# Reordered tail of a fused decoder layer: weight transposes, output projection, feed-forward down projection, and the VectorE/ScalarE row split

A Trainium2 kernel in raw Bass, reviewed for correctness before it was run.

## The reference

~~~python
import numpy as np
import jax
import jax.numpy as jnp
def _softmax(x, axis=-1):
    return jax.nn.softmax(x, axis=axis)
def _gelu(x):
    return jax.nn.gelu(x, approximate=True)
def _silu(x):
    return jax.nn.silu(x)
def _sigmoid(x):
    return jax.nn.sigmoid(x)
def _layernorm(x, axis=-1, eps=1e-05):
    m = jnp.mean(x, axis=axis, keepdims=True)
    v = jnp.var(x, axis=axis, keepdims=True)
    return (x - m) / jnp.sqrt(v + eps)
def _scatter_add(tgt, idx, src, axis=0):
    return tgt.at[idx].add(src)
def _segment_sum(src, seg, n):
    return jax.ops.segment_sum(src, seg, n)
kernel_name = 'mk_decoder_postln_d1_seqx_r8_d9b96c'
def setup_inputs(seed: int=0):
    np.random.seed(seed)
    _w = jnp.asarray
    def _rec_inputs():
        import jax
        import jax.numpy as jnp
        _rk = jax.random.key(seed)
        x = 0.0003765 + 1 * jax.random.normal(jax.random.fold_in(_rk, 1), (1, 1024, 128), jnp.float32)
        _lenS = 1024 - jax.random.randint(jax.random.fold_in(_rk, 7), (1,), 0, max(1, 1024 // 4) + 1, jnp.int32)
        _lenS2 = 6404 - jax.random.randint(jax.random.fold_in(_rk, 8), (1,), 0, max(1, 6404 // 4) + 1, jnp.int32)
        _ctx_1024P = jax.random.normal(jax.random.fold_in(_rk, 11), (1, 16, 128), jnp.float32)
        _ctx_1024c = jax.random.dirichlet(jax.random.fold_in(_rk, 511), 0.3 * jnp.ones((16,), jnp.float32), (1, 6404))
        _ctx_1024t = jnp.einsum('bsk,bkd->bsd', _ctx_1024c, _ctx_1024P)
        _ctx_1024t = _ctx_1024t * jax.lax.rsqrt(jnp.mean(jnp.square(_ctx_1024t)) + 1e-12) * 0.953939
        ctx_1024 = -0.000292821 + 1.00034 * (_ctx_1024t + 0.3 * jax.random.normal(jax.random.fold_in(_rk, 611), (1, 6404, 128), jnp.float32))
        return (x, ctx_1024)
    x, ctx_1024 = _rec_inputs()
    def _L0_attn_setup():
        import jax, jax.numpy as jnp
        import numpy as np
        B, T, D, R = (4, 256, 128, 32)
        key = jax.random.key(seed)
        kx, ku = jax.random.split(key)
        x = jax.random.normal(kx, (B, T, D), dtype=jnp.float32)
        U = jax.random.normal(ku, (D, R), dtype=jnp.float32) * 0.05
        return {'x': x, 'U': U}
    _L0_attn_all = _L0_attn_setup()
    _L0_attn_in = {k: v for k, v in _L0_attn_all.items() if k in ('U',)}
    del _L0_attn_all
    def _L0_xattn_setup():
        import jax, jax.numpy as jnp
        import numpy as np
        B, S, D, H = (2, 256, 128, 16)
        DEPTH = D // H
        def _split_heads(x):
            b, s, _ = x.shape
            return x.reshape(b, s, H, DEPTH).transpose(0, 2, 1, 3)
        key = jax.random.key(seed)
        ks = jax.random.split(key, 11)
        scale = 1.0 / np.sqrt(D)
        inp = {'v': jax.random.normal(ks[0], (B, S, D), jnp.float32), 'k': jax.random.normal(ks[1], (B, S, D), jnp.float32), 'q': jax.random.normal(ks[2], (B, S, D), jnp.float32), 'Wq': jax.random.normal(ks[3], (D, D), jnp.float32) * scale, 'bq': jnp.zeros((D,), jnp.float32), 'Wk': jax.random.normal(ks[4], (D, D), jnp.float32) * scale, 'bk': jnp.zeros((D,), jnp.float32), 'Wv': jax.random.normal(ks[5], (D, D), jnp.float32) * scale, 'bv': jnp.zeros((D,), jnp.float32), 'Wo': jax.random.normal(ks[6], (D, D), jnp.float32) * scale, 'bo': jnp.zeros((D,), jnp.float32)}
        return inp
    _L0_xattn_all = _L0_xattn_setup()
    _L0_xattn_in = {k: v for k, v in _L0_xattn_all.items() if k in ('Wq', 'bq', 'Wk', 'bk', 'Wv', 'bv', 'Wo', 'bo')}
    del _L0_xattn_all
    def _L0_ffn_setup():
        import jax, jax.numpy as jnp
        import numpy as np
        QMAX = 127.0
        def _ste_round(v):
            return v + jax.lax.stop_gradient(jnp.round(v) - v)
        def _act_fake_quant(x, clip_factor):
            scale = jax.nn.sigmoid(clip_factor) * jnp.max(jnp.abs(x)) / QMAX
            return jnp.clip(_ste_round(x / scale), -QMAX - 1.0, QMAX) * scale
        def _weight_fake_quant(w):
            scale = jnp.max(jnp.abs(w), axis=1, keepdims=True) / QMAX
            return jnp.clip(_ste_round(w / scale), -QMAX - 1.0, QMAX) * scale
        key = jax.random.key(seed)
        k1, k2, k3, k4 = jax.random.split(key, 4)
        B, S, H, I = (8, 1024, 128, 352)
        return {'x': jax.random.normal(k1, (B, S, H), dtype=jnp.float32), 'clip_x': jnp.full((1,), 4.0, dtype=jnp.float32), 'clip_down': jnp.full((1,), 4.0, dtype=jnp.float32), 'w_gate': jax.random.normal(k2, (I, H), dtype=jnp.float32) * 0.02, 'w_up': jax.random.normal(k3, (I, H), dtype=jnp.float32) * 0.02, 'w_down': jax.random.normal(k4, (H, I), dtype=jnp.float32) * 0.02}
    _L0_ffn_all = _L0_ffn_setup()
    _L0_ffn_in = {k: v for k, v in _L0_ffn_all.items() if k in ('clip_x', 'clip_down', 'w_gate', 'w_up', 'w_down')}
    del _L0_ffn_all
    return {'x': x, 'ctx_1024': ctx_1024, 'L0_attn_U': _L0_attn_in['U'], 'L0_xattn_Wq': _L0_xattn_in['Wq'], 'L0_xattn_bq': _L0_xattn_in['bq'], 'L0_xattn_Wk': _L0_xattn_in['Wk'], 'L0_xattn_bk': _L0_xattn_in['bk'], 'L0_xattn_Wv': _L0_xattn_in['Wv'], 'L0_xattn_bv': _L0_xattn_in['bv'], 'L0_xattn_Wo': _L0_xattn_in['Wo'], 'L0_xattn_bo': _L0_xattn_in['bo'], 'L0_ffn_clip_x': _L0_ffn_in['clip_x'], 'L0_ffn_clip_down': _L0_ffn_in['clip_down'], 'L0_ffn_w_gate': _L0_ffn_in['w_gate'], 'L0_ffn_w_up': _L0_ffn_in['w_up'], 'L0_ffn_w_down': _L0_ffn_in['w_down']}
def reference(x, ctx_1024, L0_attn_U, L0_xattn_Wq, L0_xattn_bq, L0_xattn_Wk, L0_xattn_bk, L0_xattn_Wv, L0_xattn_bv, L0_xattn_Wo, L0_xattn_bo, L0_ffn_clip_x, L0_ffn_clip_down, L0_ffn_w_gate, L0_ffn_w_up, L0_ffn_w_down):
    import jax
    import jax.numpy as jnp
    def _L0_attn_ref(x, U):
        import jax, jax.numpy as jnp
        import numpy as np
        B, T, D, R = (4, 256, 128, 32)
        y = jnp.einsum('btd,dr->btr', x, U)
        n = jnp.sum(y * y, axis=-1)
        cross = jnp.einsum('btr,bjr->btj', y, y)
        dist_sq = n[:, :, None] + n[:, None, :] - 2.0 * cross
        attn = jax.nn.softmax(-dist_sq, axis=-1)
        return jnp.einsum('btj,bjd->btd', attn, x)
    def _L0_xattn_ref(v, k, q, Wq, bq, Wk, bk, Wv, bv, Wo, bo):
        import jax, jax.numpy as jnp
        import numpy as np
        B, S, D, H = (2, 256, 128, 16)
        DEPTH = D // H
        def _split_heads(x):
            b, s, _ = x.shape
            return x.reshape(b, s, H, DEPTH).transpose(0, 2, 1, 3)
        qh = _split_heads(q @ Wq + bq)
        kh = _split_heads(k @ Wk + bk)
        vh = _split_heads(v @ Wv + bv)
        logits = jnp.einsum('bhsd,bhtd->bhst', qh, kh) / jnp.sqrt(jnp.asarray(DEPTH, qh.dtype))
        attn = jax.nn.softmax(logits, axis=-1)
        out = jnp.einsum('bhst,bhtd->bhsd', attn, vh)
        out = out.transpose(0, 2, 1, 3).reshape(out.shape[0], -1, D)
        return out @ Wo + bo
    def _L0_ffn_ref(x, clip_x, clip_down, w_gate, w_up, w_down):
        import jax, jax.numpy as jnp
        import numpy as np
        QMAX = 127.0
        def _ste_round(v):
            return v + jax.lax.stop_gradient(jnp.round(v) - v)
        def _act_fake_quant(x, clip_factor):
            scale = jax.nn.sigmoid(clip_factor) * jnp.max(jnp.abs(x)) / QMAX
            return jnp.clip(_ste_round(x / scale), -QMAX - 1.0, QMAX) * scale
        def _weight_fake_quant(w):
            scale = jnp.max(jnp.abs(w), axis=1, keepdims=True) / QMAX
            return jnp.clip(_ste_round(w / scale), -QMAX - 1.0, QMAX) * scale
        xq = _act_fake_quant(x, clip_x[0])
        gate = jnp.einsum('bsh,ih->bsi', xq, _weight_fake_quant(w_gate))
        up = jnp.einsum('bsh,ih->bsi', xq, _weight_fake_quant(w_up))
        h = _act_fake_quant(jax.nn.silu(gate) * up, clip_down[0])
        return jnp.einsum('bsi,hi->bsh', h, _weight_fake_quant(w_down))
    x = _layernorm(x + _L0_attn_ref(x, L0_attn_U), axis=-1)
    x = _layernorm(x + _L0_xattn_ref(ctx_1024, ctx_1024, x, L0_xattn_Wq, L0_xattn_bq, L0_xattn_Wk, L0_xattn_bk, L0_xattn_Wv, L0_xattn_bv, L0_xattn_Wo, L0_xattn_bo), axis=-1)
    x = _layernorm(x + _L0_ffn_ref(x, L0_ffn_clip_x, L0_ffn_clip_down, L0_ffn_w_gate, L0_ffn_w_up, L0_ffn_w_down), axis=-1)
    return x
_drawn_inputs = setup_inputs
def setup_inputs(seed=0):
    import zlib
    import numpy as np
    out = dict(_drawn_inputs(seed))
    spreads = {'L0_xattn_bq': (0.0, 0.361),
     'L0_xattn_bk': (0.0, 0.8),
     'L0_xattn_bv': (0.0, 0.1),
     'L0_xattn_bo': (0.0, 0.1)}
    factors = {'L0_attn_U': 8.0, 'L0_ffn_w_gate': 5.444, 'L0_ffn_w_up': 5.072, 'L0_ffn_w_down': 5.159}
    for name, (base, spread) in spreads.items():
        noise = np.random.default_rng([zlib.crc32(name.encode()), seed]).standard_normal(out[name].shape)
        drawn = base * np.exp(spread * noise) if base else spread * noise
        out[name] = jnp.asarray(drawn.astype(out[name].dtype))
    for name, factor in factors.items():
        out[name] = (out[name] * factor).astype(out[name].dtype)
    return out
~~~

## The kernel before

This version passed the check below.

Parts that the change does not touch are left out, as marked.

~~~python
from contextlib import ExitStack
import concourse.bass as bass
from concourse import mybir
F32 = mybir.dt.float32
BF16 = mybir.dt.bfloat16
I32 = mybir.dt.int32
ALU = mybir.AluOpType
ACT = mybir.ActivationFunctionType
AX = mybir.AxisListType
P = 128
D = 128
R = 32
T = 1024
TQ = T // P
HQ = 512
S = 6404
NT = -(-S // P)
LAST = S - (NT - 1) * P
CT = 3
NC = NT // CT
CK = CT * P
H = 16
DH = D // H
G = 4
NG = H // G
KR = 96
BU = 3
BPC = CT * G // BU
NP = 8
VPC = 4
AHEAD = 5
PHASES = NG * (T // HQ)
LAST_UNITS = (CT - 1) * G + 1
LAST_BPC = LAST_UNITS // BU
BPP = (NC - 1) * BPC + LAST_BPC
BLOCKS = PHASES * BPP
I = 352
IT = -(-I // P)
ISPANS = [(P, 0, 2), (I - 2 * P, 2, 3)]
EPS = 1e-5
QMAX = 127.0
ROUND = 1.5 * 2.0 ** 23
SCORE_LIMIT = 60.0
SCALE = float(DH) ** -0.5
assert NT == NC * CT and 2 * BPC == NP and NC % 4 == 1 and LAST <= P // G
assert LAST_UNITS % BU == 0 and LAST_BPC == 3 and BLOCKS % NP == 0
def decoder_layer(nc, x, ctx_in, U, Wq, bq, Wk, bk, Wv, bv, Wo, bo, clip_x, clip_down,
                  w_gate, w_up, w_down, out, score_limit=SCORE_LIMIT):
    stack = ExitStack()
    with stack:
        def sb(name, shape, dt=F32):
            return stack.enter_context(nc.sbuf_tensor(name, shape, dt))
        def sem(name):
            return stack.enter_context(nc.semaphore(name))
        k_parts_dram = nc.dram_tensor("k_parts_dram", [NC, 3, P, CK], BF16, kind="Internal")
        q_parts_dram = nc.dram_tensor("q_parts_dram", [2, 3, P, HQ], BF16, kind="Internal")
        shift_dram = nc.dram_tensor("shift_dram", [2, NG, 3, G, HQ], BF16, kind="Internal")
        ps = stack.enter_context(nc.psum_tensor("ps", [P, 8, 512], F32))
        ACC = [6, 7]
# ... lines 60 to 92 left out
        shift = sb("shift", [P, TQ])
        res = sb("res", [P, TQ, D])
        x1 = sb("x1", [P, TQ, D])
        x1_bo = sb("x1_bo", [P, TQ, D])
# ... lines 97 to 122 left out
        shift_parts = sb("shift_parts", [16, 3, P], BF16)
        w_gu = sb("w_gu", [P, 2, IT, D])
        w_dn = sb("w_dn", [P, I])
        w_gu_max = sb("w_gu_max", [P, 2, IT])
        w_gu_scale = sb("w_gu_scale", [P, 2, IT])
        w_gu_inv = sb("w_gu_inv", [P, 2, IT])
        w_dn_s = sb("w_dn_s", [P, 3])
        w_gu_q = sb("w_gu_q", [P, 2, IT, D], BF16)
        w_dn_q = sb("w_dn_q", [P, I], BF16)
        w_gu_t = sb("w_gu_t", [P, 2, I], BF16)
        w_dn_t = sb("w_dn_t", [P, IT, D], BF16)
        dn_diag = sb("dn_diag", [P, D])
        ones_sq = sb("ones_sq", [P, P])
        dn_bc = sb("dn_bc", [P, D])
        gmax = sb("gmax", [P, 8])
        gmax_row = sb("gmax_row", [1, 2])
        act_s = sb("act_s", [P, 8])
        gu_s = sb("gu_s", [P, 2, IT])
        xq_t = sb("xq_t", [P, T], BF16)
        probs_flat = probs.rearrange("p n u t -> p (n u t)")
        attn_e = probs_flat[:, (NP * BU * 512 - TQ * T):].rearrange("p (j t) -> p j t", j=TQ)
        kr = probs[:, 0].rearrange("p u t -> p (u t)").rearrange("p (k t) -> p k t", k=4)
        hq = k_parts.rearrange("p a b c -> p (a b c)")[:, 0:IT * T].rearrange("p (i t) -> p i t", i=IT)
        silu = attn_e[:, 0:IT, :]
        h_f = attn_e[:, IT:2 * IT, :]
        x2_t = attn_e[:, 2 * IT, :]
        x_loaded, u_loaded, w_loaded, ffn_w_loaded = (
            sem("x_loaded"), sem("u_loaded"), sem("w_loaded"), sem("ffn_w_loaded"))
# ... lines 151 to 172 left out
        g_turned, g_shift_step = sem("g_turned"), sem("g_shift_step")
        pe_tail, dve_tail, act_tail = sem("pe_tail"), sem("dve_tail"), sem("act_tail")
        out_written = sem("out_written")
        class Chain:
            def __init__(self, engine, semaphore):
# ... lines 178 to 182 left out
        x_rows = x.rearrange("a (p j) d -> (a p) j d", j=TQ)
        out_rows = out.rearrange("a (p j) d -> (a p) j d", j=TQ)
        ctx_flat = ctx_in.rearrange("a s d -> (a s) d")
        ctx_rows = ctx_flat[0:(NT - 1) * P, :].rearrange("(p j) d -> p j d", j=NT - 1)
# ... lines 187 to 190 left out
        def load_k(sp, slot, chunk, group, signal, counter, count):
# ... lines 192 to 194 left out
            for a in range(3):
                sp.dma_start(k_op[32 * a:32 * a + 24, slot, :, :].rearrange("p k t -> p (k t)"),
                             bass.AP(src.tensor, offsets[a], [[0, 3]] + [list(v) for v in src.ap])
                             ).then_inc(signal, 16)
        def load_q(sp, slot, half, group_rows, group, signal, counter=None, count=None):
            src = q_parts_dram[half, 0, group_rows, :].rearrange("(d k) t -> d (k t)", k=G)
            src = bass.AP(src.tensor, sp.snap(src.offset), [[P * HQ, 3]] + [list(v) for v in src.ap])
# ... lines 202 to 222 left out
        def general_shift_dve(dve):
            with dve.Fori(0, 2 * NG) as n:
                dve.memset(row_max[:], -3.0e38).then_inc(g_max_taken, 1)
                with dve.Fori(0, NC) as c:
                    for k in range(G):
                        dve.wait_ge(g_scores_done, n * (NC * G) + c * G + (k + 2))
                        dve.wait_ge(g_max_taken, n * (2 * NC * G + 1) + c * (2 * G) + (2 * k + 1))
                        dve.tensor_reduce(chunk_max[:, :, k], ps[:, 0:4, 0:CK], AX.X, ALU.max
                                          ).then_inc(g_max_taken, 1)
                        dve.wait_ge(g_max_taken, n * (2 * NC * G + 1) + c * (2 * G) + (2 * k + 2))
                        dve.tensor_tensor(row_max[:, :, k], row_max[:, :, k], chunk_max[:, :, k],
                                          ALU.max).then_inc(g_max_taken, 1)
                dve.wait_ge(g_turned, n + 2)
                dve.tensor_scalar(shift_f[:, 0, :], ps[0:16, 4, 0:P], -1.0, None, ALU.mult
                                  ).then_inc(g_shift_step, 1)
                dve.wait_ge(g_shift_step, 5 * n + 1)
# ... lines 239 to 265 left out
        def _(sp):
# ... lines 267 to 281 left out
            for w, n in ((w_gate, 0), (w_up, 1)):
                for rows, a, b in ISPANS:
                    sp.dma_start(w_gu[0:rows, n, a:b, :],
                                 w[a * P:a * P + rows * (b - a), :].rearrange("(k p) h -> p k h", p=rows)
# ... lines 286 to 339 left out
                    def load(slot, before, chunk, group):
                        load_k(sp, slot, chunk, slice(32 * group, 32 * group + 32), k_loaded[slot],
                               scores_done, before + AHEAD)
                    with sp.Fori(0, NC // 2) as r:
                        load(1 - even, f0 + r * (2 * BPC), r * 2 + 1, ph)
                        load(even, f0 + r * (2 * BPC) + BPC, r * 2 + 2, ph)
                    if ph < NG - 1:
                        load_q(sp, 1 - even, half, slice(32 * ph + 32, 32 * ph + 64), ph + 1,
                               q_loaded[1 - even])
                    else:
                        with sp.If(half < 1):
                            load_q(sp, 1 - even, 1, slice(0, 32), 0, q_loaded[1 - even])
                    load(1 - even, f0 + (NC - 1) * BPC, 0, (ph + 1) % NG)
            sp.wait_ge(k_loaded[0], 48 * (4 * NC + 1))
            sp.wait_ge(dve_tail, TAIL_OUT)
            sp.dma_start(out_rows[:, 0:TQ // 2, :], res[:, 0:TQ // 2, :]).then_inc(out_written, 16)
            sp.wait_ge(out_written, 32)
        @block.gpsimd
        def _(pool):
            chain = Chain(pool, pool_step)
            chain.step(pool.memset(ident[:], 0.0))
            chain.step(pool.affine_select(out=ident[:], in_=ident[:], compare_op=ALU.not_equal,
                                          fill=1.0, base=0, pattern=[[-1, P]], channel_multiplier=1))
            pool.memset(n_sel[:], 0.0)
            pool.memset(two[:], 2.0)
            pool.memset(y_rhs[:], 0.0)
            chain.step(pool.memset(last_rows[:], 1.0))
            pool.memset(eps_col[:], EPS)
            pool.memset(round_col[:], ROUND)
            chain.step(pool.memset(y_lhs[:], 0.0))
            pool.memset(n_sel[:, R:R + 1], -0.5)
# ... lines 371 to 412 left out
        def _(act):
# ... lines 414 to 423 left out
            def turn_ctx(c0, k, first):
                act.wait_ge(ctx_turned, c0 + (k + 1))
                if not (first and k < 2):
                    act.wait_ge(v_projected, c0 + (k - 1))
                act.activation(ctx_t[:, k % 2, :], ps[:, k % 2, 0:CK], ACT.Copy).then_inc(ctx_t_ready, 1)
            def whole(c0, k, first):
                act.wait_ge(k_projected, c0 + (k + 1))
                if not (first and k < 2):
                    act.wait_ge(k_r_ready, c0 + (k - 1))
                act.activation(kf[:, k % 2, :], ps[:, 2 + k % 2, 0:CK], ACT.Identity,
# ... lines 434 to 444 left out
            def prepare(c0, k, first, fresh):
                if not fresh or k >= 1:
                    if first and k == 1:
                        act.wait_ge(dve_setup, V_BIAS)
                    whole(c0, k - 1, first)
# ... lines 450 to 492 left out
            second_part(NC - 1, 0)
            act.preload_act_table(ACT.Exp)
            act.wait_ge(k_parts_ready, NC)
            with act.Fori(0, BLOCKS // NP) as r:
                for s in range(NP):
                    act.wait_ge(scores_done, r * NP + (s + 1 + AHEAD))
                    act.activation(probs[:, s], ps[:, 3 * (s % 2):3 * (s % 2) + 3, :], ACT.Exp,
                                   scale=SCALE).then_inc(probs_ready, 1)
            for half in range(2):
                act.wait_ge(pe_tail, TAIL_ATT_T[half])
                act.activation(o_t[:, HQ * half:HQ * half + HQ], ps[:, half, :], ACT.Copy
                               ).then_inc(act_tail, 1)
            act.preload_act_table(ACT.Sqrt)
            def norm(signal, target):
                act.wait_ge(dve_tail, signal)
                for j in range(TQ // 2, TQ):
                    last = act.activation(target[:, j, :], res[:, j, :], ACT.Identity,
                                          scale=rstd[:, j:j + 1], bias=shift[:, j:j + 1])
                return last
            act.wait_ge(dve_tail, TAIL_VAR2)
            act.activation(rstd[:], mean_var[:, :, 1], ACT.Sqrt, bias=eps_col[:]).then_inc(act_tail, 1)
            norm(TAIL_NORM2, x2).then_inc(act_tail, 1)
            act.preload_act_table(ACT.Silu)
            act.wait_ge(dve_tail, TAIL_S2)
            act.activation(x2_t[:, HQ:T], ps[:, 1, :], ACT.Identity, scale=act_s[:, 1:2],
                           bias=round_col[:]).then_inc(act_tail, 1)
            for rows, a, b in ISPANS:
                for i in range(a, b):
                    act.wait_ge(pe_tail, TAIL_GU + i)
                    act.wait_ge(dve_tail, TAIL_XQ)
                    bank = 4 * (i % 2)
                    act.activation(silu[0:rows, i, :], ps[0:rows, bank:bank + 2, :], ACT.Silu,
                                   scale=gu_s[0:rows, 0, i:i + 1]).then_inc(act_tail, 1)
            act.preload_act_table(ACT.Sqrt)
            act.wait_ge(dve_tail, TAIL_S3)
            for rows, i in ((P, 1), (I - 2 * P, 2)):
                act.activation(h_f[0:rows, i, :], h_f[0:rows, i, :], ACT.Identity,
                               scale=act_s[0:rows, 3:4], bias=round_col[0:rows, :]).then_inc(act_tail, 1)
            act.wait_ge(dve_tail, TAIL_VAR3)
            act.activation(rstd[:], mean_var[:, :, 1], ACT.Sqrt, bias=eps_col[:]).then_inc(act_tail, 1)
            norm(TAIL_NORM3, res).then_inc(act_tail, 1)
            act.wait_ge(act_tail, ACT_OUT)
            act.dma_start(out_rows[:, TQ // 2:TQ, :], res[:, TQ // 2:TQ, :]).then_inc(out_written, 16)
        def spread(dve, js):
            for j in js:
                last = dve.bn_stats(stats[:, j, :], res[:, j, :])
            return last
        def moments(dve):
            for j in range(TQ):
                last = dve.bn_aggr(mean_var[:, j, :], stats[:, j, :])
            return last
        def normalise(dve, target, js):
            for j in js:
                last = dve.tensor_scalar(target[:, j, :], res[:, j, :], mean_var[:, j, 0:1],
                                         rstd[:, j:j + 1], ALU.subtract, ALU.mult)
            return last
        @block.vector
        def _(dve):
# ... lines 551 to 561 left out
            def split(c0, k, first):
# ... lines 563 to 571 left out
                if not first:
                    dve.wait_ge(k_parts_ready, c0 + (k - 3))
                dve.tensor_reduce(k_abs[:, bass.ds(c0 + k, 1)], kf[:, kk, :], AX.X, ALU.max,
                                  apply_absolute_value=True)
                dve.tensor_tensor(kr[:, k % 4, :], kf[:, kk, :], k_parts[:, k % 4, 0, :],
# ... lines 577 to 587 left out
            def ffn_weights():
                dve.wait_ge(ffn_w_loaded, FFN_LOADS)
                for rows, a, b in ISPANS:
                    dve.tensor_reduce(w_gu_max[0:rows, :, a:b], w_gu[0:rows, :, a:b, :], AX.X, ALU.max,
                                      apply_absolute_value=True)
                chain.step(dve.tensor_reduce(w_dn_s[:, 0:1], w_dn[:], AX.X, ALU.max,
                                             apply_absolute_value=True))
                for rows, a, b in ISPANS:
                    dve.tensor_scalar(w_gu_scale[0:rows, :, a:b], w_gu_max[0:rows, :, a:b], 1.0 / QMAX,
                                      None, ALU.mult)
                chain.step(dve.tensor_scalar(w_dn_s[:, 1:2], w_dn_s[:, 0:1], 1.0 / QMAX, None, ALU.mult))
                for rows, a, b in ISPANS:
                    dve.reciprocal(w_gu_inv[0:rows, :, a:b], w_gu_scale[0:rows, :, a:b])
                chain.step(dve.reciprocal(w_dn_s[:, 2:3], w_dn_s[:, 1:2]))
                each = [(w_gu[0:rows, n, i, :], w_gu_inv[0:rows, n, i:i + 1], w_gu_q[0:rows, n, i, :])
                        for rows, a, b in ISPANS for i in range(a, b) for n in range(2)]
                each.append((w_dn[:], w_dn_s[:, 2:3], w_dn_q[:]))
                for w, inv, _ in each:
                    last = dve.tensor_scalar(w, w, inv, QMAX, ALU.mult, ALU.min)
                chain.step(last)
                for w, _, _ in each:
                    last = dve.tensor_scalar(w, w, -QMAX - 1.0, ROUND, ALU.max, ALU.add)
                chain.step(last)
                for w, _, q in each:
                    last = dve.tensor_scalar(q, w, ROUND, None, ALU.subtract)
                dve.tensor_scalar(dn_diag[:], ident[:], w_dn_s[:, 1:2], None, ALU.mult)
                chain.step(last)
            ffn_weights()
# ... lines 616 to 619 left out
            for j in range(TQ):
                last = dve.scalar_tensor_tensor(out=res[:, j, :],
                                                in0=ps[:, 6 + j // 4, P * (j % 4):P * (j % 4) + P],
                                                scalar=attn_rden[:, j:j + 1], in1=x_nat[:, j, :],
# ... lines 624 to 630 left out
            chain.step(dve.reciprocal(rstd[:], rstd[:]))
            normalise(dve, x1, range(TQ)).then_inc(dve_setup, 1)
            split(4, 1, False)
            split(4, 2, False)
            for half in range(2):
# ... lines 636 to 639 left out
                dve.tensor_tensor(q_parts[:, half, 2, :], qr[:, half, :], q_parts[:, half, 1, :],
                                  ALU.subtract).then_inc(q_parts_ready, 1)
                dve.tensor_reduce(q_abs[:, half:half + 1], qf[:, half, :], AX.X, ALU.max,
                                  apply_absolute_value=True)
            dve.wait_ge(act_setup, ACT_SIG)
            chain.step(dve.tensor_scalar(sig[:], sig[:], 1.0, None, ALU.add))
            chain.step(dve.reciprocal(sig[:], sig[:]))
            chain.step(dve.tensor_scalar(sig[:], sig[:], 1.0 / QMAX, None, ALU.mult))
            split(4, 3, False)
            with dve.Fori(2, NC // 4) as r:
# ... lines 650 to 653 left out
            dve.wait_ge(v_ready, NC)
            dve.tensor_reduce(kq_max[:, 0:1], k_abs[:], AX.X, ALU.max)
            chain.step(dve.tensor_reduce(kq_max[:, 1:2], q_abs[:], AX.X, ALU.max))
            dve.tensor_tensor(kq_max[:, 2:3], kq_max[:, 0:1], kq_max[:, 1:2], ALU.mult
                              ).then_inc(dve_setup, 1)
            dve.wait_ge(pe_setup, SETUP_BOUND)
            chain.step(dve.tensor_reduce(bound[:, 0:H],
                                         ps[0:1, 1, 0:D].rearrange("p (g d k) -> p g k d", d=DH, k=G),
                                         AX.X, ALU.add))
            chain.step(dve.tensor_reduce(bound[:, H:H + 1], bound[:, 0:H], AX.X, ALU.max))
            dve.tensor_scalar(flag[:], bound[:, H:H + 1], score_limit / SCALE, None, ALU.is_gt
                              ).then_inc(flag_ready, 1)
            dve.wait_ge(flag_ready, 1)
# ... lines 667 to 700 left out
                    divide_acc(half * NG + ph, 1 - even, half * NG + (ph + 1))
                    with dve.Fori(1, NC // 2) as r:
                        stage(even, m + r * 2, r * (2 * CT), head)
                        stage(1 - even, m + r * 2 + 1, r * (2 * CT) + CT, head)
                    stage(even, m + (NC - 1), (NC - 1) * CT, head)
            copy_acc(1, PHASES * NC)
            divide_acc(PHASES, 1, PHASES + 1)
            dve.wait_ge(x1_bo_ready, 1)
            for b in range(2):
                dve.wait_ge(pe_tail, TAIL_WO[b])
                chain.step(dve.tensor_tensor(res[:, 4 * b:4 * b + 4, :].rearrange("p j d -> p (j d)"),
                                             ps[:, WO_BANKS[b], :],
                                             x1_bo[:, 4 * b:4 * b + 4, :].rearrange("p j d -> p (j d)"),
                                             ALU.add))
                last = spread(dve, range(4 * b, 4 * b + 4))
            chain.step(last)
            moments(dve).then_inc(dve_tail, 1)
            dve.wait_ge(pe_tail, TAIL_DN_BC)
            dve.tensor_copy(dn_bc[:], ps[:, 4, 0:D]).then_inc(dve_tail, 1)
            dve.wait_ge(pe_tail, TAIL_W_T)
            wt = ps[:, 5, :].bitcast(BF16)
            for n in range(2):
                dve.tensor_copy(w_gu_t[:, n, :], wt[:, n * 512:n * 512 + I]).then_inc(dve_tail, 1)
            wt = ps[:, 3, :].bitcast(BF16)
            for rows, a, b in ISPANS:
                dve.tensor_copy(w_dn_t[0:rows, a:b, :].rearrange("p a b -> p (a b)"),
                                wt[0:rows, a * P:b * P]).then_inc(dve_tail, 1)
            def norm(std, target):
                dve.wait_ge(act_tail, std)
                chain.step(dve.reciprocal(rstd[:], rstd[:]))
                dve.scalar_tensor_tensor(out=shift[:], in0=mean_var[:, :, 0], scalar=-1.0, in1=rstd[:],
                                         op0=ALU.mult, op1=ALU.mult).then_inc(dve_tail, 1)
                normalise(dve, target, range(TQ // 2)).then_inc(dve_tail, 1)
            norm(ACT_STD2, x2)
            dve.wait_ge(dve_tail, TAIL_X2)
            dve.wait_ge(act_tail, ACT_X2)
            def global_scale(column, signal):
                dve.wait_ge(pe_tail, signal)
                dve.tensor_reduce(gmax_row[:, column:column + 1], ps[0:1, 2, 0:P], AX.X, ALU.max
                                  ).then_inc(dve_tail, 1)
                dve.wait_ge(pe_tail, signal + 1)
                chain.step(dve.tensor_scalar(act_s[:, 2 * column:2 * column + 1], ps[:, 2, P:P + 1],
                                             sig[:, column:column + 1], None, ALU.mult))
                dve.reciprocal(act_s[:, 2 * column + 1:2 * column + 2],
                               act_s[:, 2 * column:2 * column + 1]).then_inc(dve_tail, 1)
            dve.tensor_reduce(gmax[:, 0:1], x2[:].rearrange("p j d -> p (j d)"), AX.X, ALU.max,
                              apply_absolute_value=True).then_inc(dve_tail, 1)
            global_scale(0, TAIL_MAX2)
            dve.wait_ge(dve_tail, TAIL_S2)
            chain.step(dve.tensor_scalar(x2_t[:, 0:HQ], ps[:, 0, :], act_s[:, 1:2], ROUND, ALU.mult,
                                         ALU.add))
            dve.tensor_scalar(xq_t[:, 0:HQ], x2_t[:, 0:HQ], ROUND, QMAX, ALU.subtract, ALU.min)
            for rows, a, b in ISPANS:
                dve.tensor_scalar(gu_s[0:rows, :, a:b], w_gu_scale[0:rows, :, a:b],
                                  act_s[0:rows, 0:1], None, ALU.mult)
            dve.wait_ge(act_tail, ACT_XR)
            chain.step(dve.tensor_scalar(xq_t[:, HQ:T], x2_t[:, HQ:T], ROUND, QMAX, ALU.subtract,
                                         ALU.min))
            dve.tensor_scalar(xq_t[:], xq_t[:], -QMAX - 1.0, None, ALU.max).then_inc(dve_tail, 1)
            for rows, a, b in ISPANS:
                for i in range(a, b):
                    dve.wait_ge(act_tail, ACT_SILU + i)
                    bank = 4 * (i % 2) + 2
                    chain.step(dve.scalar_tensor_tensor(
                        out=h_f[0:rows, i, :], in0=ps[0:rows, bank:bank + 2, :].rearrange("p b t -> p (b t)"),
                        scalar=gu_s[0:rows, 1, i:i + 1], in1=silu[0:rows, i, :],
                        op0=ALU.mult, op1=ALU.mult))
                    last = dve.tensor_reduce(gmax[0:rows, 1 + i:2 + i], h_f[0:rows, i, :], AX.X, ALU.max,
                                             apply_absolute_value=True)
                    last.then_inc(dve_tail, 1)
            dve.wait_ge(dve_tail, TAIL_GU_FREE + IT)
            dve.tensor_reduce(gmax[:, 4:5], gmax[:, 1:1 + IT], AX.X, ALU.max).then_inc(dve_tail, 1)
            global_scale(1, TAIL_MAX3)
            dve.wait_ge(dve_tail, TAIL_S3)
            chain.step(dve.tensor_scalar(h_f[:, 0, :], h_f[:, 0, :], act_s[:, 3:4], ROUND, ALU.mult,
                                         ALU.add))
            for rows, i in ((P, 0), (P, 1), (I - 2 * P, 2)):
                if i:
                    dve.wait_ge(act_tail, ACT_HR + i - 1)
                chain.step(dve.tensor_scalar(hq[0:rows, i, :], h_f[0:rows, i, :], ROUND, QMAX,
                                             ALU.subtract, ALU.min))
                last = dve.tensor_scalar(hq[0:rows, i, :], hq[0:rows, i, :], -QMAX - 1.0, None, ALU.max)
            last.then_inc(dve_tail, 1)
            for b in range(2):
                js = slice(4 * b, 4 * b + 4)
                dve.wait_ge(pe_tail, TAIL_DOWN + b)
                chain.step(dve.scalar_tensor_tensor(
                    out=res[:, js, :], in0=ps[:, b, :].rearrange("p (j d) -> p j d", j=4),
                    scalar=act_s[:, 2:3],
                    in1=bass.AP(dn_bc[:].tensor, dn_bc[:].offset, [list(dn_bc[:].ap[0]), [0, 4], [1, D]]),
                    op0=ALU.mult, op1=ALU.mult))
                chain.step(dve.tensor_tensor(res[:, js, :], res[:, js, :], x2[:, js, :], ALU.add))
                last = spread(dve, range(4 * b, 4 * b + 4))
            chain.step(last)
            moments(dve).then_inc(dve_tail, 1)
            norm(ACT_STD3, res)
        @block.tensor
        def _(pe):
# ... lines 799 to 811 left out
            def turn(c0, k, first):
                pe.wait_ge(ctx_loaded[k % 4], c0 * 4 + 16)
                if not (first and k < 2):
                    pe.wait_ge(ctx_t_ready, c0 + (k - 1))
                for j in range(CT):
                    last = pe.transpose(ps[:, k % 2, P * j:P * j + P], ctx_nat[:, k % 4, j, :], ident[:])
                last.then_inc(ctx_turned, 1)
            def project(c0, k, first):
                pe.wait_ge(ctx_t_ready, c0 + (k + 1))
                if not (first and k < 2):
                    pe.wait_ge(kf_ready, c0 + (k - 1))
                    pe.wait_ge(v_ready, c0 + (k - 1))
# ... lines 824 to 851 left out
            def attend(j):
                pe.wait_ge(attn_e_ready, j + 1)
                for b in range(2):
                    last = pe.matmul(ps[:, 4 + b, :], x_nat[:, j, :], attn_e[:, j, HQ * b:HQ * b + HQ],
                                     start=(j == 0), stop=(j == TQ - 1), skip_group_check=True)
                if j == TQ - 1:
                    last.then_inc(attn_o_done, 1)
# ... lines 859 to 894 left out
            for parity, (signal, ahead) in enumerate(((values_done, 1), (scores_done, AHEAD))):
                pe.matmul(ps[:, ACC[parity], :], zeros_bf[:, 0:P], zeros_bf[:], start=True, stop=True,
                          skip_group_check=True).then_inc(signal, ahead)
            pe.wait_ge(ctx_loaded[0], 16 * (NC // 4) + 32)
            pe.wait_ge(ctx_t_ready, NC - 2)
# ... lines 900 to 912 left out
            def scores(slot, q, ph, last_chunk, s):
                for u in range(BU):
                    bank = BU * ((ph * BPP + s) % 2) + u
                    j, k = divmod(s * BU + u, G)
                    if last_chunk and j == CT - 1:
                        for k in range(G):
                            a = P // G * k
                            last = pe.matmul(ps[a:a + P // G, bank, :],
                                             k_op[0:KR, slot, k, P * j + a:P * j + a + P // G],
                                             q_op[0:KR, q, k, :], start=True, stop=True,
                                             skip_group_check=True)
                    else:
                        last = pe.matmul(ps[:, bank, :], k_op[0:KR, slot, k, P * j:P * j + P],
                                         q_op[0:KR, q, k, :], start=True, stop=True)
                last.then_inc(scores_done, 1)
            def values(slot, ph, first_block, j, last_chunk, first=False, a=0, b=HQ):
                for k in range(G):
                    block, u = divmod(j * G + (0 if last_chunk and j == CT - 1 else k), BU)
                    last = pe.matmul(ps[32 * k:32 * k + DH + 1, ACC[ph % 2], a:b],
                                     v_op[:, slot, j, (DH + 1) * k:(DH + 1) * (k + 1)],
                                     probs[:, (first_block + block) % NP, u, a:b], start=first,
                                     stop=True, skip_group_check=True)
                last.then_inc(values_done, 2 if last_chunk and j == CT - 1 else 1)
            def chunk(ph, c, i=None, reach=0):
                m = ph * NC + c
                slot, q = m % 2, ph % 2
                f = ph * BPP + c * BPC
                def at(count, step):
                    return count if i is None else i * (reach * step) + count
                for s in range(LAST_BPC if c == NC - 1 else BPC):
                    pe.wait_ge(probs_ready, at(f + s + 1, BPC))
# ... lines 944 to 956 left out
                    else:
                        values(1 - slot, ph, f - BPC, 1, False, a=s * (HQ // 4), b=(s + 2) * (HQ // 4))
                    if c == 1 and s == 2:
                        turn_acc(1 - q, ph + 1)
            def turn_acc(parity, count):
# ... lines 962 to 979 left out
            def turn_att(half):
                for st in range(4):
                    last = pe.transpose(ps[:, half, P * st:P * st + P],
                                        att[:, st, 1 + 4 * half:5 + 4 * half].rearrange(
                                            "p g k d -> p (g k d)"), ident[:])
                last.then_inc(pe_tail, 1)
            def project_out(half):
                pe.wait_ge(act_tail, half + 1)
                for st in range(4):
                    j = 4 * half + st
                    last = pe.matmul(ps[:, WO_BANKS[half], P * st:P * st + P],
                                     o_t[:, P * j:P * j + P], wo_sb[:], start=True, stop=True)
                last.then_inc(pe_tail, 1)
            turn_att(0)
            turn_acc(1, PHASES + 1)
            project_out(0)
            pe.wait_ge(acc_free, PHASES + 2)
            turn_att(1)
            project_out(1)
            pe.matmul(ps[:, 4, 0:D], ones_sq[:], dn_diag[:], start=True, stop=True).then_inc(pe_tail, 1)
            wt = ps[:, 5, :].bitcast(BF16)
            for rows, a, b in ISPANS:
                for i in range(a, b):
                    for n in range(2):
                        pe.transpose(wt[:, n * 512 + i * P:n * 512 + i * P + rows],
                                     w_gu_q[0:rows, n, i, :], ident_bf[0:rows, 0:rows])
            wt = ps[:, 3, :].bitcast(BF16)
            for rows, a, b in ISPANS:
                for i in range(a, b):
                    last = pe.transpose(wt[0:rows, i * P:i * P + P], w_dn_q[:, i * P:i * P + rows],
                                        ident_bf[:])
            last.then_inc(pe_tail, 1)
            pe.wait_ge(dve_tail, TAIL_X2)
            pe.wait_ge(act_tail, ACT_X2)
            for j in range(TQ):
                pe.transpose(ps[:, j // 4, P * (j % 4):P * (j % 4) + P], x2[:, j, :], ident[:])
            def spread_max(column, at, first):
                pe.wait_ge(dve_tail, at)
                pe.transpose(ps[0:1, 2, 0:P], gmax[:, column:column + 1], ident[:]).then_inc(pe_tail, 1)
                pe.wait_ge(dve_tail, at + 1)
                pe.matmul(ps[:, 2, P:P + 1], ones_row[:], gmax_row[:, first:first + 1], start=True,
                          stop=True).then_inc(pe_tail, 1)
            spread_max(0, TAIL_GM2, 0)
            pe.wait_ge(dve_tail, TAIL_XQ)
            for rows, a, b in ISPANS:
                for i in range(a, b):
                    if i >= 2:
                        pe.wait_ge(dve_tail, TAIL_GU_FREE + i - 1)
                    for n in range(2):
                        for half in range(2):
                            last = pe.matmul(ps[0:rows, 4 * (i % 2) + 2 * n + half, :],
                                             w_gu_t[:, n, i * P:i * P + rows],
                                             xq_t[:, HQ * half:HQ * half + HQ], start=True, stop=True)
                    last.then_inc(pe_tail, 1)
            spread_max(4, TAIL_GM3, 1)
            pe.wait_ge(dve_tail, TAIL_HQ)
            for j in range(TQ):
                for rows, a, b in ISPANS:
                    for i in range(a, b):
                        last = pe.matmul(ps[:, j // 4, P * (j % 4):P * (j % 4) + P],
                                         hq[0:rows, i, P * j:P * j + P], w_dn_t[0:rows, i, :],
                                         start=(i == 0), stop=(i == IT - 1))
                if j % 4 == 3:
                    last.then_inc(pe_tail, 1)
W_LOADS = 16 * 6
FFN_LOADS = 16 * 7
SETUP_XT, SETUP_YT, SETUP_BIAS, SETUP_NROW, SETUP_NCOL, SETUP_OT, SETUP_X1T = 1, 2, 3, 4, 5, 6, 7
SETUP_Q = 8
SETUP_BOUND = 10
V_XT, V_Y, V_BIAS, V_YL, V_NROW, V_NORMS, V_RES, V_VAR, V_X1, V_KQ = 1, 2, 3, 4, 5, 6, 7, 8, 9, 10
ACT_SIG, ACT_OT, ACT_STD1, ACT_X1T, ACT_Q = 2, 3, 4, 5, 6
TAIL_ATT_T, TAIL_WO = (1, 3), (2, 4)
TAIL_DN_BC, TAIL_W_T, TAIL_MAX2, TAIL_GU, TAIL_MAX3, TAIL_DOWN = 5, 6, 7, 9, 12, 14
WO_BANKS = [6, 2]
TAIL_VAR2, TAIL_NORM2, TAIL_X2, TAIL_GM2, TAIL_S2, TAIL_XQ = 1, 7, 8, 9, 11, 12
TAIL_GU_FREE = 12
TAIL_GM3, TAIL_S3, TAIL_HQ, TAIL_VAR3, TAIL_NORM3, TAIL_OUT = 16, 18, 19, 20, 21, 22
ACT_STD2, ACT_X2, ACT_XR, ACT_SILU, ACT_HR, ACT_STD3, ACT_OUT = 3, 4, 5, 6, 9, 11, 12
_INS = ['x', 'ctx_1024', 'L0_attn_U', 'L0_xattn_Wq', 'L0_xattn_bq', 'L0_xattn_Wk', 'L0_xattn_bk',
        'L0_xattn_Wv', 'L0_xattn_bv', 'L0_xattn_Wo', 'L0_xattn_bo', 'L0_ffn_clip_x',
        'L0_ffn_clip_down', 'L0_ffn_w_gate', 'L0_ffn_w_up', 'L0_ffn_w_down']
def kernel(**inputs):
    import numpy as _np
    import concourse.bacc as _bacc
    from concourse import mybir as _mybir
    from concourse.bass_utils import run_bass_kernel_spmd as _run
    nc = _bacc.Bacc("TRN2", target_bir_lowering=False, num_devices=1)
    arrays, args = {}, []
    for name in _INS:
        a = _np.ascontiguousarray(inputs[name])
        arrays[f"in_{name}_dram"] = a
        args.append(nc.dram_tensor(f"in_{name}_dram", a.shape, _mybir.dt.from_np(a.dtype),
                                   kind="ExternalInput").ap())
    args.append(nc.dram_tensor("out_0_dram", (1, T, D), F32, kind="ExternalOutput").ap())
# ... lines 1074 to 1077 left out
~~~

## The change

The change shortens the kernel's serial tail. The feed-forward weight transposes move ahead of the second half of the output projection, so VectorE can copy `dn_bc` and `w_gu_t` out while that half is still pending. The down projection now loops over the 128-feature slices outermost, so TensorE can start on slice 0 of `hq` as soon as VectorE has quantised it. VectorE normalises five of the eight row groups instead of four, and the semaphore targets are renumbered to match.

~~~diff
--- before.py
+++ after.py
@@ -28,8 +28,9 @@
 BPC = CT * G // BU
 NP = 8
 VPC = 4
 AHEAD = 5
+DVE_ROWS = 5
 PHASES = NG * (T // HQ)
 LAST_UNITS = (CT - 1) * G + 1
 LAST_BPC = LAST_UNITS // BU
 BPP = (NC - 1) * BPC + LAST_BPC
@@ -351,9 +352,9 @@
                             load_q(sp, 1 - even, 1, slice(0, 32), 0, q_loaded[1 - even])
                     load(1 - even, f0 + (NC - 1) * BPC, 0, (ph + 1) % NG)
             sp.wait_ge(k_loaded[0], 48 * (4 * NC + 1))
             sp.wait_ge(dve_tail, TAIL_OUT)
-            sp.dma_start(out_rows[:, 0:TQ // 2, :], res[:, 0:TQ // 2, :]).then_inc(out_written, 16)
+            sp.dma_start(out_rows[:, 0:DVE_ROWS, :], res[:, 0:DVE_ROWS, :]).then_inc(out_written, 16)
             sp.wait_ge(out_written, 32)
         @block.gpsimd
         def _(pool):
             chain = Chain(pool, pool_step)
@@ -504,9 +505,9 @@
                                ).then_inc(act_tail, 1)
             act.preload_act_table(ACT.Sqrt)
             def norm(signal, target):
                 act.wait_ge(dve_tail, signal)
-                for j in range(TQ // 2, TQ):
+                for j in range(DVE_ROWS, TQ):
                     last = act.activation(target[:, j, :], res[:, j, :], ACT.Identity,
                                           scale=rstd[:, j:j + 1], bias=shift[:, j:j + 1])
                 return last
             act.wait_ge(dve_tail, TAIL_VAR2)
@@ -531,9 +532,9 @@
             act.wait_ge(dve_tail, TAIL_VAR3)
             act.activation(rstd[:], mean_var[:, :, 1], ACT.Sqrt, bias=eps_col[:]).then_inc(act_tail, 1)
             norm(TAIL_NORM3, res).then_inc(act_tail, 1)
             act.wait_ge(act_tail, ACT_OUT)
-            act.dma_start(out_rows[:, TQ // 2:TQ, :], res[:, TQ // 2:TQ, :]).then_inc(out_written, 16)
+            act.dma_start(out_rows[:, DVE_ROWS:TQ, :], res[:, DVE_ROWS:TQ, :]).then_inc(out_written, 16)
         def spread(dve, js):
             for j in js:
                 last = dve.bn_stats(stats[:, j, :], res[:, j, :])
             return last
@@ -712,16 +713,17 @@
                                              ps[:, WO_BANKS[b], :],
                                              x1_bo[:, 4 * b:4 * b + 4, :].rearrange("p j d -> p (j d)"),
                                              ALU.add))
                 last = spread(dve, range(4 * b, 4 * b + 4))
+                if b == 0:
+                    dve.wait_ge(pe_tail, TAIL_DN_BC)
+                    dve.tensor_copy(dn_bc[:], ps[:, 4, 0:D]).then_inc(dve_tail, 1)
+                    dve.wait_ge(pe_tail, TAIL_W_T)
+                    wt = ps[:, 5, :].bitcast(BF16)
+                    for n in range(2):
+                        dve.tensor_copy(w_gu_t[:, n, :], wt[:, n * 512:n * 512 + I]).then_inc(dve_tail, 1)
             chain.step(last)
             moments(dve).then_inc(dve_tail, 1)
-            dve.wait_ge(pe_tail, TAIL_DN_BC)
-            dve.tensor_copy(dn_bc[:], ps[:, 4, 0:D]).then_inc(dve_tail, 1)
-            dve.wait_ge(pe_tail, TAIL_W_T)
-            wt = ps[:, 5, :].bitcast(BF16)
-            for n in range(2):
-                dve.tensor_copy(w_gu_t[:, n, :], wt[:, n * 512:n * 512 + I]).then_inc(dve_tail, 1)
             wt = ps[:, 3, :].bitcast(BF16)
             for rows, a, b in ISPANS:
                 dve.tensor_copy(w_dn_t[0:rows, a:b, :].rearrange("p a b -> p (a b)"),
                                 wt[0:rows, a * P:b * P]).then_inc(dve_tail, 1)
@@ -729,9 +731,9 @@
                 dve.wait_ge(act_tail, std)
                 chain.step(dve.reciprocal(rstd[:], rstd[:]))
                 dve.scalar_tensor_tensor(out=shift[:], in0=mean_var[:, :, 0], scalar=-1.0, in1=rstd[:],
                                          op0=ALU.mult, op1=ALU.mult).then_inc(dve_tail, 1)
-                normalise(dve, target, range(TQ // 2)).then_inc(dve_tail, 1)
+                normalise(dve, target, range(DVE_ROWS)).then_inc(dve_tail, 1)
             norm(ACT_STD2, x2)
             dve.wait_ge(dve_tail, TAIL_X2)
             dve.wait_ge(act_tail, ACT_X2)
             def global_scale(column, signal):
@@ -778,10 +780,10 @@
                 if i:
                     dve.wait_ge(act_tail, ACT_HR + i - 1)
                 chain.step(dve.tensor_scalar(hq[0:rows, i, :], h_f[0:rows, i, :], ROUND, QMAX,
                                              ALU.subtract, ALU.min))
-                last = dve.tensor_scalar(hq[0:rows, i, :], hq[0:rows, i, :], -QMAX - 1.0, None, ALU.max)
-            last.then_inc(dve_tail, 1)
+                dve.tensor_scalar(hq[0:rows, i, :], hq[0:rows, i, :], -QMAX - 1.0, None, ALU.max
+                                  ).then_inc(dve_tail, 1)
             for b in range(2):
                 js = slice(4 * b, 4 * b + 4)
                 dve.wait_ge(pe_tail, TAIL_DOWN + b)
                 chain.step(dve.scalar_tensor_tensor(
@@ -994,9 +996,8 @@
             turn_acc(1, PHASES + 1)
             project_out(0)
             pe.wait_ge(acc_free, PHASES + 2)
             turn_att(1)
-            project_out(1)
             pe.matmul(ps[:, 4, 0:D], ones_sq[:], dn_diag[:], start=True, stop=True).then_inc(pe_tail, 1)
             wt = ps[:, 5, :].bitcast(BF16)
             for rows, a, b in ISPANS:
                 for i in range(a, b):
@@ -1008,8 +1009,9 @@
                 for i in range(a, b):
                     last = pe.transpose(wt[0:rows, i * P:i * P + P], w_dn_q[:, i * P:i * P + rows],
                                         ident_bf[:])
             last.then_inc(pe_tail, 1)
+            project_out(1)
             pe.wait_ge(dve_tail, TAIL_X2)
             pe.wait_ge(act_tail, ACT_X2)
             for j in range(TQ):
                 pe.transpose(ps[:, j // 4, P * (j % 4):P * (j % 4) + P], x2[:, j, :], ident[:])
@@ -1031,30 +1033,30 @@
                                              w_gu_t[:, n, i * P:i * P + rows],
                                              xq_t[:, HQ * half:HQ * half + HQ], start=True, stop=True)
                     last.then_inc(pe_tail, 1)
             spread_max(4, TAIL_GM3, 1)
-            pe.wait_ge(dve_tail, TAIL_HQ)
-            for j in range(TQ):
-                for rows, a, b in ISPANS:
-                    for i in range(a, b):
+            for rows, a, b in ISPANS:
+                for i in range(a, b):
+                    pe.wait_ge(dve_tail, TAIL_HQ + i)
+                    for j in range(TQ):
                         last = pe.matmul(ps[:, j // 4, P * (j % 4):P * (j % 4) + P],
                                          hq[0:rows, i, P * j:P * j + P], w_dn_t[0:rows, i, :],
-                                         start=(i == 0), stop=(i == IT - 1))
-                if j % 4 == 3:
-                    last.then_inc(pe_tail, 1)
+                                         start=(i == 0), stop=(i == IT - 1), skip_group_check=True)
+                        if i == IT - 1 and j % 4 == 3:
+                            last.then_inc(pe_tail, 1)
 W_LOADS = 16 * 6
 FFN_LOADS = 16 * 7
 SETUP_XT, SETUP_YT, SETUP_BIAS, SETUP_NROW, SETUP_NCOL, SETUP_OT, SETUP_X1T = 1, 2, 3, 4, 5, 6, 7
 SETUP_Q = 8
 SETUP_BOUND = 10
 V_XT, V_Y, V_BIAS, V_YL, V_NROW, V_NORMS, V_RES, V_VAR, V_X1, V_KQ = 1, 2, 3, 4, 5, 6, 7, 8, 9, 10
 ACT_SIG, ACT_OT, ACT_STD1, ACT_X1T, ACT_Q = 2, 3, 4, 5, 6
-TAIL_ATT_T, TAIL_WO = (1, 3), (2, 4)
-TAIL_DN_BC, TAIL_W_T, TAIL_MAX2, TAIL_GU, TAIL_MAX3, TAIL_DOWN = 5, 6, 7, 9, 12, 14
+TAIL_ATT_T, TAIL_WO = (1, 3), (2, 6)
+TAIL_DN_BC, TAIL_W_T, TAIL_MAX2, TAIL_GU, TAIL_MAX3, TAIL_DOWN = 4, 5, 7, 9, 12, 14
 WO_BANKS = [6, 2]
-TAIL_VAR2, TAIL_NORM2, TAIL_X2, TAIL_GM2, TAIL_S2, TAIL_XQ = 1, 7, 8, 9, 11, 12
+TAIL_VAR2, TAIL_NORM2, TAIL_X2, TAIL_GM2, TAIL_S2, TAIL_XQ = 4, 7, 8, 9, 11, 12
 TAIL_GU_FREE = 12
-TAIL_GM3, TAIL_S3, TAIL_HQ, TAIL_VAR3, TAIL_NORM3, TAIL_OUT = 16, 18, 19, 20, 21, 22
+TAIL_GM3, TAIL_S3, TAIL_HQ, TAIL_VAR3, TAIL_NORM3, TAIL_OUT = 16, 18, 19, 22, 23, 24
 ACT_STD2, ACT_X2, ACT_XR, ACT_SILU, ACT_HR, ACT_STD3, ACT_OUT = 3, 4, 5, 6, 9, 11, 12
 _INS = ['x', 'ctx_1024', 'L0_attn_U', 'L0_xattn_Wq', 'L0_xattn_bq', 'L0_xattn_Wk', 'L0_xattn_bk',
         'L0_xattn_Wv', 'L0_xattn_bv', 'L0_xattn_Wo', 'L0_xattn_bo', 'L0_ffn_clip_x',
         'L0_ffn_clip_down', 'L0_ffn_w_gate', 'L0_ffn_w_up', 'L0_ffn_w_down']
~~~

## The check

The check is the build for the chip, then a run in the instruction-level simulator with its race detector on. The run must end, and the outputs must be finite and agree with the reference within bounds. The ways it can end:

A. it passes
B. a data race: two accesses to the same memory (SBUF, PSUM or DRAM) that nothing orders, a PSUM bank conflict among them
C. a semaphore race: a wait that different increments can meet, or an increment or clear that is not ordered with a wait and can change what the wait sees
D. deadlock or hang: instructions wait on each other for ever, whether the build finds the cycle, the simulator stops, or the run times out
E. NaN or inf turns up in an output or on the way
F. wrong values: finite, but they differ from the reference by more than the check allows
G. a read of memory that was never written or still holds another tile's data, or an access out of bounds
H. the build refuses the kernel: no space, an operand or instruction that the hardware rules do not allow, or a check of the builder such as low-precision accumulation
I. the chip stops the program with an error

## The review, before the run

**Semaphore counts.**
- `pe_tail` now runs: `turn_att(0)` 1, `project_out(0)` 2, `turn_att(1)` 3, `dn_diag` matmul 4, weight transposes 5, `project_out(1)` 6. These agree with `TAIL_ATT_T, TAIL_WO = (1, 3), (2, 6)`, `TAIL_DN_BC` 4 and `TAIL_W_T` 5. After them come 7 and 8 (`spread_max`), 9–11 (gate/up), 12 and 13, then 14 and 15 for `TAIL_DOWN + b`.
- `dve_tail` now runs: `dn_bc` 1, `w_gu_t` 2 and 3, moments 4 (`TAIL_VAR2`), `w_dn_t` 5 and 6, shift 7, x2 8. It continues 9, 10, 11, 12 (`TAIL_XQ`), 13–15, 16 (`TAIL_GM3`), 17, 18 (`TAIL_S3`), then `hq` 19, 20, 21. Moments are 22, shift 23, output 24. All the constants match.
- `act_tail` keeps its twelve increments. Each of the three semaphores is raised by one engine in order, so no wait can be met by the wrong increment.

**Deadlock.** After `b == 0` VectorE waits for `pe_tail` 4 and 5. TensorE reaches those from `turn_att(1)`, which needs only `acc_free`. `project_out(1)` needs `act_tail` 2, which ScalarE raises after `pe_tail` 3. There is no cycle.

**Banks in the reordered part.** `dn_bc` uses bank 4, `w_gu` bank 5, `w_dn` bank 3, `project_out(1)` bank 2, and VectorE's first residual reads bank 6. The earlier Exp reads of banks 0–5 finish before `act_tail` 1, which `project_out(0)` still waits on first. Each VectorE copy follows the matching `pe_tail` value. This is safe.

**Row split.** VectorE covers `range(DVE_ROWS)` and ScalarE `range(DVE_ROWS, TQ)`. The two output DMAs use the same boundary and wait on `TAIL_OUT` and `ACT_OUT`. Readers of x2 wait on both engines. This is safe.

**hq handoff.** Each slice's second operation raises `dve_tail`, and TensorE waits `TAIL_HQ + i`. The slices are disjoint. Banks 0 and 1, last used by gate/up slice 2, were drained before `dve_tail` 15. For the result, `j == 3` closes bank 0 and `j == 7` closes bank 1 at the last slice. VectorE reads bank 0 while TensorE writes bank 1. This is safe.

**Down-projection accumulation: the place that deserves the least trust.** The output is `ps[:, j // 4, P * (j % 4):P * (j % 4) + P]`, so four `j` groups share each bank and all 128 partitions. The old order finished one `j` (three slices) before starting the next. With `i` outermost, four groups are open in a bank at once, and each opens with `start=(i == 0)`.

The Trainium skill's page "PSUM — Partial Sum Buffer" says that a start matmul clears the written bits of the whole 2 KiB bank over the quadrants it writes. A later non-start matmul then overwrites wherever the bit is clear.

Trace of bank 0:
- At `i = 0`, `j = 0` starts and sets bits for columns 0–127.
- `j = 1` starts, clears the bank's bits, and sets 128–255. `j = 2` and `j = 3` do the same in turn.
- After the pass only columns 384–511 have their bits set, although all the data is still there.
- At `i = 1`, `j = 0, 1, 2` find clear bits and overwrite, so the slice-0 sum is lost. `j = 3` adds correctly.
- At `i = 2`, all four add.

Bank 1 behaves the same for `j = 4..6`. Six of eight row groups, 768 of 1024 tokens, lose 128 of the 352 hidden features. The added `skip_group_check=True` stops the builder objecting to interleaved groups. It does not change the bits. `attend` also interleaves groups, but each of its groups owns a full bank.

**Size.** With the scaled weights, gate, up and the down-projection output are all of order one, similar to the normalised residual. Losing over a third of the sum moves most rows far beyond rounding. The final layernorm keeps the result finite. Nothing unwritten is read, and no race arises, since all the matmuls are on TensorE in order.

Chances: A 6%, B 3%, C 1%, D 2%, E 1%, F 83%, G 1%, H 2%, I 1%.

Forecast: F.

## The result

The version gave wrong values.

~~~text
output 0 (1, 1024, 128): relative error 4.503e-01 (under 2e-2 is asked for); farthest at (0, 122, 41): -1.8746932744979858 for 1.9213566780090332
~~~

## The repair

A later version passed the same check. Against the failing version:

~~~diff
--- before.py
+++ after.py
@@ -1028,27 +1028,27 @@
                     if i >= 2:
                         pe.wait_ge(dve_tail, TAIL_GU_FREE + i - 1)
                     for n in range(2):
                         for half in range(2):
                             last = pe.matmul(ps[0:rows, 4 * (i % 2) + 2 * n + half, :],
                                              w_gu_t[:, n, i * P:i * P + rows],
                                              xq_t[:, HQ * half:HQ * half + HQ], start=True, stop=True)
                     last.then_inc(pe_tail, 1)
             spread_max(4, TAIL_GM3, 1)
-            for rows, a, b in ISPANS:
-                for i in range(a, b):
-                    pe.wait_ge(dve_tail, TAIL_HQ + i)
-                    for j in range(TQ):
+            pe.wait_ge(dve_tail, TAIL_HQ + IT - 1)
+            for j in range(TQ):
+                for rows, a, b in ISPANS:
+                    for i in range(a, b):
                         last = pe.matmul(ps[:, j // 4, P * (j % 4):P * (j % 4) + P],
                                          hq[0:rows, i, P * j:P * j + P], w_dn_t[0:rows, i, :],
-                                         start=(i == 0), stop=(i == IT - 1), skip_group_check=True)
-                        if i == IT - 1 and j % 4 == 3:
-                            last.then_inc(pe_tail, 1)
+                                         start=(i == 0), stop=(i == IT - 1))
+                if j % 4 == 3:
+                    last.then_inc(pe_tail, 1)
 W_LOADS = 16 * 6
 FFN_LOADS = 16 * 7
 SETUP_XT, SETUP_YT, SETUP_BIAS, SETUP_NROW, SETUP_NCOL, SETUP_OT, SETUP_X1T = 1, 2, 3, 4, 5, 6, 7
 SETUP_Q = 8
 SETUP_BOUND = 10
 V_XT, V_Y, V_BIAS, V_YL, V_NROW, V_NORMS, V_RES, V_VAR, V_X1, V_KQ = 1, 2, 3, 4, 5, 6, 7, 8, 9, 10
 ACT_SIG, ACT_OT, ACT_STD1, ACT_X1T, ACT_Q = 2, 3, 4, 5, 6
 TAIL_ATT_T, TAIL_WO = (1, 3), (2, 6)
 TAIL_DN_BC, TAIL_W_T, TAIL_MAX2, TAIL_GU, TAIL_MAX3, TAIL_DOWN = 4, 5, 7, 9, 12, 14
~~~

## Why

The fault is the new loop order of the down projection together with its start flag. `for j in range(TQ):` now sits inside the loop over `i`. The matmul writes `ps[:, j // 4, P * (j % 4):P * (j % 4) + P]` with `start=(i == 0)`. Four values of `j` therefore share one bank and all 128 partitions, and each keeps an accumulation group open across the three slices.

The Trainium skill's page "PSUM — Partial Sum Buffer" says that a start matmul clears the written bits, not the data, of the whole 2 KiB bank on the quadrants it writes. A matmul without start adds where the bit is set and overwrites where it is clear.

For bank 0:

- Slice 0: `j = 0` sets the bits of columns 0–127. The start of `j = 1` clears them and sets 128–255. `j = 2` and `j = 3` repeat this. Only columns 384–511 end with bits set.
- Slice 1: `j = 0, 1, 2` find clear bits and overwrite the slice-0 sums. `j = 3` adds.
- Slice 2: all four add.

Bank 1 loses slice 0 for `j = 4, 5, 6` in the same way. So 6 of 8 row groups, 768 of 1024 tokens, lack 128 of 352 hidden features. Every result is finite.

The message fits. Tokens are laid out as `(p j)` with `j=TQ`, and 122 = 15 · 8 + 2, so the farthest element has `j = 2`, an affected group. Down-projection sums for `j` of 3 or 7 should be right.

The size fits too, as a rough estimate:

- The scaled weights give gate a standard deviation near 1.23 and up one near 1.15.
- silu(gate) · up then has a mean square near 0.76, and the down output a variance near 2.85, beside a residual of variance 1.
- The lost slice is about 0.364 · 2.85 / 3.85 = 0.27 of the variance before the last layernorm.
- That gives a relative error near 0.54 on affected rows and 0.54 · √0.75 ≈ 0.47 overall. The tool reports 4.503e-01.

The estimate assumes a root-mean-square error measure, whose definition is not printed.

In the repair, the lines that cure the fault put `for j in range(TQ):` back outside. Each `j` now runs its three slices to the end before the next start. A later start still clears the earlier groups' bits, but nothing is left to add to them, and their data stays. This is a cure, because the order of the writes changes.

`pe.wait_ge(dve_tail, TAIL_HQ + IT - 1)` waits for 21, the third `hq` increment. The restored order needs it, since `j = 0` reads all three slices at once. Dropping `skip_group_check=True`, which by its name only switches off a check, should not change the arithmetic. The simplified `if j % 4 == 3:` only follows the nesting.

The rest of the change survives unchanged in the version that passes: `DVE_ROWS`, the moved `project_out(1)`, the earlier copies to `dn_bc` and `w_gu_t`, the per-slice `hq` increments and all renumbered targets. None of it has to do with the failure.

The repair gives up the overlap of TensorE with the quantising of `hq`. A variant that keeps it is `start=(i == 0 and j % 4 == 0)`: one start per bank, with the other groups overwriting clear bits at slice 0 in disjoint columns. The same skill page describes that idiom for disjoint columns. Not run.

The evidence does not show the error row by row. It also does not show what the check would have said without `skip_group_check=True`.

## On a chip

It would do the same harm on a chip. The skill's PSUM page reports, as measured on trn2, that a second start in the same bank and quadrant makes the first group's next matmul overwrite its partial sum, with no error raised. This rests on that page; no chip run is shown.

## The review in hindsight

The review named the fault and the right letter. The deciding step was to ask which groups share a bank after the loop exchange: "four groups are open in a bank at once, and each opens with `start=(i == 0)`". It then followed the written bits slice by slice and counted six of eight row groups losing slice 0. The reported farthest element falls in one of those groups.

It also separated this place from `attend`, which interleaves two groups but gives each its own bank. Its closed suspicions about semaphore counts, the moved transposes and the row split are borne out, since those parts are unchanged in the version that passes.

One statement went further than the evidence: "The added `skip_group_check=True` stops the builder objecting to interleaved groups." No message shows such an objection, or any group check of the builder, so this is an inference from the flag's name. The verdict did not depend on it.

## What to carry to other kernels

When a matmul loop is reordered so that the contraction index moves outward, list the accumulation groups then open in each PSUM bank and quadrant. If two or more are open and each begins with its own start, every later start clears the earlier groups' bits, and their next matmul overwrites instead of adding wherever the bit is still clear, even when the groups use disjoint columns. Finish each group before the next begins, give each open group its own bank or quadrant, or, for groups with disjoint columns, start only the first matmul issued in that bank and quadrant. Where `skip_group_check=True` appears alongside such a reorder, trace the written bits by hand.
